# A change to a kernel

A Trainium2 kernel in raw Bass. Each change is traced through the code before it is run; then its result is given, and at the end why.

## The inputs

From the reference program:

~~~python
kernel_name = 'mk_gnn_resnorm_d2_gnn_r8_156d92'
~~~

The reference program's inputs, by name, type and shape:

~~~text
x: float32 [6250, 128]
src: int32 [106250]
dst: int32 [106250]
L0_gnn_W_in: float32 [128, 256]
L0_gnn_b_in: float32 [256]
L0_gnn_router_W: float32 [3, 512, 8]
L0_gnn_router_b: float32 [3, 8]
L0_gnn_weak_W: float32 [3, 4, 256, 256]
L0_gnn_weak_b: float32 [3, 4, 256]
L0_gnn_strong_W1: float32 [3, 4, 256, 512]
L0_gnn_strong_b1: float32 [3, 4, 512]
L0_gnn_strong_W2: float32 [3, 4, 512, 256]
L0_gnn_strong_b2: float32 [3, 4, 256]
L0_gnn_conf_W: float32 [3, 256, 1]
L0_gnn_conf_b: float32 [3, 1]
L0_gnn_W_out: float32 [256, 128]
L0_gnn_b_out: float32 [128]
L1_gnn_W1: float32 [128, 128]
L1_gnn_a_src1: float32 [4, 32]
L1_gnn_a_dst1: float32 [4, 32]
L1_gnn_b1: float32 [128]
L1_gnn_W2: float32 [128, 128]
L1_gnn_a_src2: float32 [1, 128]
L1_gnn_a_dst2: float32 [1, 128]
L1_gnn_b2: float32 [128]
~~~

## The kernel

This version passes the check below. Parts that the changes do not touch are left out, as marked.

~~~python
import concourse.bass as bass
from concourse import mybir
from contextlib import ExitStack
F32 = mybir.dt.float32
BF16 = mybir.dt.bfloat16
I32 = mybir.dt.int32
U32 = mybir.dt.uint32
ALU = mybir.AluOpType
ACT = mybir.ActivationFunctionType
AX = mybir.AxisListType
P = 128
N = 6250
E = 106250
GROUPS = -(-N // P)
NP = GROUPS * P
ET = 832
EP = ET * P
DUMMY = NP
IN, H, LAYERS = 128, 256, 3
LOOPS = 3750
NW, NS = 4, 4
NE = NW + NS
HEADS, HID = 4, 32
HC = HID + 1
GW = HEADS * HC + HEADS
SLOTS = 4
RING = 32
UNITS = RING // SLOTS
GSLOTS = 8
GUNITS = RING // GSLOTS
LEAST = 8
RUN = 64
COLS = GROUPS * RUN + RUN
MROW = 4 + RUN
# ... lines 35 to 50 stand in the diff
SCOLS = ET // SROWS
DCHUNK = 13
EARLY_X = 6
EARLY = FIRST_OF[TURNS - 2]
LOWEST = -1.5e38
DUMMY_SCORE = -1.0e38
EPS_LN = 1e-5
EPS_GAT = 1e-16
def w(eng, sem, value):
    if not (isinstance(value, int) and value <= 0):
        eng.wait_ge(sem, value)
def gnn_kernel(nc, x, src, dst, W_in, b_in, router_W, router_b, weak_W, weak_b, strong_W1, strong_b1,
               strong_W2, strong_b2, conf_W, conf_b, W_out, b_out, W1, a_src1, a_dst1, b1, W2, a_src2,
               a_dst2, b2, out):
    ctx = ExitStack()
    with ctx:
        def sb(name, shape, dt=F32):
            return ctx.enter_context(nc.sbuf_tensor(name, shape, dt))
        def sem(name):
            return ctx.enter_context(nc.semaphore(name))
        def dram(name, shape, dt=F32):
            return nc.dram_tensor(name, shape, dt, kind="Internal").ap()
        hidden_tab = [dram(f"hidden_tab{i}", [NP + 1, H if i else HP]) for i in range(LAYERS)]
        gat_tab = [dram(f"gat_tab{i}", [NP + 1, GW]) for i in range(2)]
        meta_tab = dram("meta_tab", [NP, MROW], I32)
        slot_tab = dram("slot_tab", [P, CAP], I32)
        place_tab = dram("place_tab", [P, CAP], I32)
        parts_tab = dram("parts_tab", [6, LAYERS * NW * H], BF16)
        PART_ROWS = (0, 32, 64)
        h_res = sb("h_res", [P, GROUPS, H])
        x_res = sb("x_res", [P, GROUPS, IN])
        perm = sb("perm", [P, GROUPS, 4], I32)
        rdeg = sb("rdeg", [P, GROUPS])
        self_on = sb("self_on", [P, GROUPS])
        loop_on = sb("loop_on", [P, GROUPS])
        loop_cap = sb("loop_cap", [P, GROUPS])
        ring = sb("ring", [P, RING, HP])
        spots = sb("spots", [P, 2 * RING], I32)
        stage = sb("stage", [P, 2, RING], I32)
        slot_at = sb("slot_at", [P, GROUPS + 1], I32)
        unit_at = sb("unit_at", [P, GROUPS + 1], I32)
        gunit_at = sb("gunit_at", [P, GROUPS + 1], I32)
        cum_full = sb("cum_full", [1, GROUPS + 1], I32)
        most_i = sb("most_i", [1, 1], I32)
        before_cut = sb("before_cut", [P, GROUPS + 1, SLOTS])
        gcut = sb("gcut", [P, GROUPS + 1])
        ad = [sb(f"ad{i}", [P, GROUPS, HEADS]) for i in range(2)]
        wbuf = sb("wbuf", [P, 10240])
        meta = wbuf[:, 0:GROUPS * MROW].bitcast(I32).rearrange("p (g k) -> p g k", k=MROW)
        run_raw = meta[:, :, 4:MROW]
        slots_sb = wbuf[:, GROUPS * MROW:GROUPS * MROW + COLS].bitcast(I32)
        dst_rows = wbuf[:, 0:GROUPS * P].rearrange("p (g e) -> p g e", e=P)
        d_at = GROUPS * MROW + COLS
        bucket1h = wbuf[:, d_at:d_at + GROUPS * P // 2].bitcast(BF16).rearrange("p (g b) -> p g b", b=P)
        wk_w = wbuf[:, 0:2048].rearrange("p (k n) -> p k n", k=2)
        w1_w = wbuf[:, 2048:6144].rearrange("p (k s n) -> p k s n", k=2, s=NS)
        w2_w = wbuf[:, 6144:10240].rearrange("p (c s n) -> p c s n", c=4, s=NS)
        from_cut = wbuf[:, GROUPS * GW:GROUPS * GW + GROUPS * GSLOTS].rearrange("p (g s) -> p g s", s=GSLOTS)
        to_cut = wbuf[:, GROUPS * (GW + GSLOTS):GROUPS * (GW + 2 * GSLOTS)].rearrange("p (g s) -> p g s", s=GSLOTS)
        gat_rows = h_res[:, :, 0:GW]
        own_score = h_res[:, :, GW:GW + HEADS]
        targets = h_res[:].rearrange("p g (c n) -> p (g c) n", n=GSLOTS * HEADS)
        iota = sb("iota", [P, P])
        iota_b = sb("iota_b", [P, P], BF16)
        ident = sb("ident", [P, P])
        ones_b = sb("ones_b", [P, P], BF16)
        ones_row = sb("ones_row", [1, P])
        dummy_score = sb("dummy_score", [1, HEADS])
        bias_all = sb("bias_all", [P, 2, LAYERS * NW * H // P])
        bias_parts_all = sb("bias_parts_all", [P, 3, 2, LAYERS * NW * H // P], BF16)
        z_at = d_at + GROUPS * P // 2
        hist = wbuf[0:GROUPS, z_at:z_at + 3 * P].rearrange("p (a n) -> p a n", n=P)
        row_pre = sb("row_pre", [GROUPS, 1])
        bucket = sb("bucket", [P, GROUPS], BF16)
        bkt_first = sb("bkt_first", [P, 1])
        zeros = wbuf[:, z_at + 3 * P:z_at + 4 * P]
        rank = sb("rank", [P, GROUPS])
        deg_p = sb("deg_p", [P, GROUPS])
        kmax = sb("kmax", [GROUPS, 1])
        most_f = sb("most_f", [1, 1])
# ... lines 131 to 136 left out
        room_x = [x_flat[:, i * TEAM * H:(i + 1) * TEAM * H] for i in range(6)]
# ... lines 138 to 157 left out
        h_team_t = sb("h_team_t", [P, 2, TEAM * P])
        agg_team_t = sb("agg_team_t", [P, 2, TEAM * P])
# ... lines 160 to 162 left out
        strong = [sb(f"strong{i}", [P, 4, TEAM * P]) for i in range(2)]
        weak = [sb(f"weak{i}", [P, NW, H]) for i in range(2)]
        scaled_d = sb("scaled_d", [P, TEAM, H])
# ... lines 166 to 176 left out
        rank_i = prep_room[:, 5 * P + GROUPS * 4:5 * P + GROUPS * 7].bitcast(I32).rearrange("p (a g) -> p a g", g=GROUPS)
# ... lines 178 to 198 left out
        logit = sb("logit", [P, TEAM, NE + 1])
        top = sb("top", [P, TEAM, 8])
        top_at = sb("top_at", [P, TEAM, 8], U32)
        top_f = sb("top_f", [P, TEAM, 2])
        ex_in = sb("ex_in", [P, TEAM, 2])
        ex = sb("ex", [P, TEAM, 2])
        gate_n = sb("gate_n", [P, TEAM, 4])
        gate_ab = sb("gate_ab", [P, 2, TEAM, NE])
        gates = sb("gates", [P, TEAM, NE])
        ln_st = sb("ln_st", [P, TEAM, 6])
# ... lines 209 to 248 left out
        agg_ready, tr_ready, tr_copied = sem("agg_ready"), sem("tr_ready"), sem("tr_copied")
# ... lines 250 to 407 left out
        def _(pool):
# ... lines 409 to 451 left out
            for g in range(GROUPS):
                pool.indirect_dma_start(out=meta_tab, out_offset=bass.IndirectOffsetOnAxis(ap=rank_i[:, 2, g:g + 1], axis=0),
# ... lines 454 to 461 left out
            with pool.If(most > RUN):
# ... lines 463 to 465 left out
                with pool.Fori(0, GROUPS) as g:
# ... lines 467 to 470 left out
                    with pool.Fori(c0, c1) as c:
                        pool.drain()
                        nc.gpsimd.tensor_scalar(long_off[:, 0:1], long_off[:, 0:1], float(E), None, ALU.min)
# ... lines 474 to 484 left out
                        nc.gpsimd.tensor_tensor(run_f[:, 0:1], run_f[:, 0:1], run_m[:, 0:1], ALU.mult)
                        pool.drain()
                        nc.gpsimd.tensor_scalar(long_raw[:], run_f[:, 0:1], float(DUMMY), None, ALU.add)
# ... lines 488 to 501 left out
            for r in range(LAYERS + 2):
# ... lines 503 to 533 left out
                if r == LAYERS - 1:
                    pool.wait_ge(ring_free, bodies * (UNITS * LAYERS) + UNITS)
                    pool.sem_inc(half_begun, 1)
                    pool.wait_ge(agg_ready, LAYERS * TURNS)
# ... lines 538 to 553 left out
        def _(dve):
# ... lines 555 to 557 left out
            nc.vector.memset(off_all[:, GROUPS:GROUPS + 1], float(E))
# ... lines 559 to 561 left out
            nc.vector.tensor_scalar(sample, sample, 7, None, ALU.logical_shift_right)
# ... lines 563 to 574 left out
            dve.drain().then_inc(s_tot, 1)
            dve.wait_ge(s_pre, 1)
            nc.vector.tensor_copy(row_pre[:], ps_sum[0:GROUPS, 256:257])
            dve.drain()
            nc.vector.scalar_tensor_tensor(hist[:, 2, :], hist[:, 1, :], row_pre[:], hist[:, 0, :], ALU.add, ALU.subtract)
            dve.drain().then_inc(s_off, 1)
            dve.wait_ge(s_offT, 1)
            nc.vector.tensor_scalar(row_f, ps_tr[:, P:P + GROUPS], -1.0, 0.0, ALU.add, ALU.max)
            dve.drain()
            nc.vector.tensor_copy(row_at, row_f)
            dve.drain().then_inc(s_rows, 1)
            def bias_parts(rows, parts):
                for nth, row in enumerate(PART_ROWS):
                    rest, part_of = rows[row:row + 1, :], parts[row:row + 1, :]
                    nc.vector.tensor_copy(part_of, rest)
                    for _ in range(nth):
                        dve.drain()
                        nc.vector.tensor_tensor(rest, rest, part_of, ALU.subtract)
                        dve.drain()
                        nc.vector.tensor_copy(part_of, rest)
            dve.wait_ge(s_par, 16 * PAR_DMAS)
            bias_parts(bias_in, in_parts)
            dve.drain().then_inc(s_in_parts, 1)
            nc.vector.tensor_copy(bias_parts_all[:, 0, :, :], bias_all[:])
            for nth in range(1, len(PART_ROWS)):
                dve.drain()
                nc.vector.tensor_tensor(bias_all[:], bias_all[:], bias_parts_all[:, nth - 1, :, :], ALU.subtract)
                dve.drain()
                nc.vector.tensor_copy(bias_parts_all[:, nth, :, :], bias_all[:])
            dve.drain().then_inc(s_parts, 1)
            for c, landed in enumerate(row_landed):
                those = slice(c * DCHUNK, min(c * DCHUNK + DCHUNK, GROUPS))
                count = min(DCHUNK, GROUPS - c * DCHUNK)
                dve.wait_ge(landed, 16 * count)
                nc.vector.tensor_tensor(dst_rows[:, those, :], dst_rows[:, those, :].bitcast(I32),
                                        nodes[:, those].unsqueeze(2).to_broadcast([P, count, P]), ALU.is_lt)
                dve.drain()
                nc.vector.tensor_reduce(in_row[:, those], dst_rows[:, those, :], AX.X, ALU.add)
                dve.drain()
                nc.vector.scalar_tensor_tensor(off_n[:, those], row_f[:, those], float(P), in_row[:, those], ALU.mult, ALU.add)
                dve.drain()
                nc.vector.tensor_copy(meta[:, those, 1], off_n[:, those])
                dve.drain().then_inc(s_first, 1)
            nc.vector.memset(slots_sb, DUMMY).then_inc(s_blank, 1)
            dve.wait_ge(s_next, 1)
            nc.vector.tensor_tensor(deg_n, ps_tr[:, 0:GROUPS], off_n, ALU.subtract)
            dve.drain()
            nc.vector.tensor_scalar(bucket[:], deg_n[:], float(P - 1), None, ALU.min)
            nc.vector.tensor_copy(meta[:, :, 2], deg_n[:])
            nc.vector.tensor_copy(meta[:, :, 0], nodes)
            nc.vector.tensor_scalar(meta[:, :, 3], nodes, float(HP), None, ALU.mult)
            nc.vector.tensor_scalar(row_i[:], row_i[:], 1, None, ALU.bitwise_and)
            dve.drain()
            nc.vector.tensor_copy(odd_rows[:], row_i[:])
            nc.vector.tensor_scalar(even_rows[:], row_i[:], 0.0, None, ALU.is_equal)
            nc.vector.tensor_tensor(bucket1h, iota_b[:].unsqueeze(1).to_broadcast([P, GROUPS, P]),
                                    bucket[:].unsqueeze(2).to_broadcast([P, GROUPS, P]), ALU.is_equal).then_inc(s_bkt, 1)
            dve.wait_ge(s_bsum, 1)
            nc.vector.tensor_copy(bkt_count[:], ps_sum[:, 0:GROUPS])
            dve.drain()
            nc.vector.tensor_tensor_scan(bkt_sum[:], bkt_count[:], zeros[:, 0:GROUPS], 0.0, ALU.add, ALU.add)
            dve.drain().then_inc(s_bscan, 1)
            dve.wait_ge(s_below, 1)
            nc.vector.tensor_tensor(bkt_first[:], ps_sum[:, 128:129], bkt_sum[:, GROUPS - 1:GROUPS], ALU.add)
            dve.drain()
            nc.vector.tensor_scalar(bkt_first[:], bkt_first[:], -1.0, float(NP), ALU.mult, ALU.add)
            dve.drain()
            nc.vector.scalar_tensor_tensor(bkt_base[:], bkt_sum[:], bkt_first[:], bkt_count[:], ALU.add, ALU.subtract)
            dve.drain().then_inc(s_base, 1)
            for g in range(0, GROUPS, BATCH):
                n = min(BATCH, GROUPS - g)
                own = (ps_gate, ps_moe)[g // BATCH % 2][:, 0:n * P].rearrange("p (a b) -> p a b", b=P)
                dve.wait_ge(s_own, g + n)
                dve.drain()
                nc.vector.tensor_tensor(sort_tmp[:, 0:n, :], own, bucket1h[:, g:g + n, :], ALU.mult).then_inc(s_rank, n)
                dve.drain()
                nc.vector.tensor_reduce(rank[:, g:g + n], sort_tmp[:, 0:n, :], AX.X, ALU.add)
            dve.drain()
            nc.vector.tensor_copy(rank_i[:, 0, :], rank[:])
            dve.drain()
# ... lines 655 to 662 stand in the diff
            runs = run_m.rearrange("p (g k) -> p g k", k=RUN)
            places = iota[:, 0:RUN].unsqueeze(1).to_broadcast([P, GROUPS, RUN])
            def each(a):
                return a.unsqueeze(2).to_broadcast([P, GROUPS, RUN])
            dve.wait_ge(s_perm, 16)
            nc.vector.tensor_copy(deg_p[:], meta[:, :, 2])
            nc.vector.tensor_copy(node, meta[:, :, 0])
            nc.vector.tensor_copy(perm[:], meta[:, :, 0:4])
            dve.drain()
            nc.vector.tensor_scalar(rdeg[:], deg_p[:], 1.0, None, ALU.max)
            nc.vector.tensor_scalar(last_at, deg_p[:], -1.0, None, ALU.add)
            nc.vector.tensor_scalar(loop_on[:], node, float(LOOPS), None, ALU.is_lt)
            dve.drain()
            nc.vector.reciprocal(rdeg[:], rdeg[:])
            nc.vector.tensor_scalar(node, node, float(-DUMMY), None, ALU.add)
            dve.wait_ge(s_h0s, GROUPS // 2 + 1)
            nc.vector.tensor_tensor(runs, places, each(last_at), ALU.is_equal)
            nc.vector.tensor_scalar(run_f.rearrange("p (g k) -> p g k", k=RUN), run_raw, float(-DUMMY), None, ALU.add)
            dve.drain()
            nc.vector.tensor_tensor(run_m, run_m, run_f, ALU.mult)
            dve.drain()
            nc.vector.tensor_reduce(last_at, runs, AX.X, ALU.add)
            dve.drain()
            nc.vector.tensor_tensor(self_on[:], last_at, node, ALU.is_equal)
            dve.drain()
            nc.vector.tensor_tensor(deg_p[:], deg_p[:], self_on[:], ALU.subtract)
            nc.vector.tensor_tensor(loop_on[:], loop_on[:], self_on[:], ALU.add)
            dve.drain().then_inc(s_degp, 1)
            nc.vector.tensor_tensor(runs, places, each(deg_p[:]), ALU.is_lt)
            nc.vector.tensor_copy(perm[:, :, 2], deg_p[:])
            nc.vector.tensor_scalar(loop_cap[:], loop_on[:], 0.0, None, ALU.is_gt)
            dve.drain()
            nc.vector.tensor_scalar(loop_cap[:], loop_cap[:], -0.5, -2.0 * LOWEST, ALU.add, ALU.mult)
            dve.wait_ge(s_degT, 1)
            nc.vector.tensor_reduce(kmax[:], ps_tr[0:GROUPS, 256:384], AX.X, ALU.max)
            dve.drain()
            nc.vector.tensor_scalar(kmax[:], kmax[:], float(LEAST), None, ALU.max)
            dve.drain().then_inc(s_kmax, 1)
            dve.wait_ge(s_cumP, 1)
            starts = ps_sum[:, 128:128 + GROUPS + 1]
            nc.vector.tensor_copy(slot_at[:], starts)
            nc.vector.tensor_scalar(cum_at[:], starts[0:1, :], float(COLS - RUN), None, ALU.min)
            nc.vector.tensor_reduce(most_f[:], ps_sum[0:1, 256:256 + GROUPS], AX.X, ALU.max)
            dve.drain()
            nc.vector.tensor_copy(most_i[:], most_f[:])
            nc.vector.tensor_scalar(unit_at[:], slot_at[:], SLOTS.bit_length() - 1, None, ALU.logical_shift_right)
            nc.vector.tensor_scalar(gunit_at[:], slot_at[:], GSLOTS.bit_length() - 1, None, ALU.logical_shift_right)
            nc.vector.tensor_scalar(cut_i[:, 0, :], slot_at[:], SLOTS - 1, None, ALU.bitwise_and)
            nc.vector.tensor_scalar(cut_i[:, 1, :], slot_at[:], GSLOTS - 1, None, ALU.bitwise_and)
            nc.vector.tensor_copy(cum_full[:, 0:GROUPS], slot_at[0:1, 0:GROUPS])
            nc.vector.tensor_scalar(cum_full[:, GROUPS:GROUPS + 1], starts[0:1, GROUPS:GROUPS + 1], float(RING), None, ALU.add)
            dve.drain()
            nc.vector.tensor_copy(cut_f[:], cut_i[:, 0, :])
            nc.vector.tensor_copy(gcut[:], cut_i[:, 1, :])
            nc.vector.tensor_scalar(cum_full[:, GROUPS:GROUPS + 1], cum_full[:, GROUPS:GROUPS + 1], RING.bit_length() - 1,
                                    RING.bit_length() - 1, ALU.logical_shift_right, ALU.logical_shift_left)
            dve.drain().then_inc(s_cum, 1)
            nc.vector.tensor_tensor(before_cut[:], iota[:, 0:SLOTS].unsqueeze(1).to_broadcast([P, GROUPS + 1, SLOTS]),
                                    cut_f[:].unsqueeze(2).to_broadcast([P, GROUPS + 1, SLOTS]), ALU.is_lt)
            nc.vector.tensor_tensor(run_f, run_f, run_m, ALU.mult)
            dve.drain()
            nc.vector.tensor_scalar(run_raw, run_f.rearrange("p (g k) -> p g k", k=RUN), float(DUMMY), None, ALU.add)
            dve.drain().then_inc(s_compact, 1)
            dve.wait_ge(s_blanked, 16)
            def compact(g):
                at = dve.value_load(cum_at[0:1, bass.ds(g, 1)], min_val=0, max_val=COLS - RUN)
                dve.wait_ge(s_compact, g + 1)
                nc.vector.tensor_scalar(slots_sb[:, bass.ds(at, RUN)], run_raw[:, bass.ds(g, 1), :].rearrange("p a k -> p (a k)"),
                                        0.0, None, ALU.add).then_inc(s_compact, 1)
            with dve.Fori(0, GROUPS // 2) as i:
                compact(i * 2)
            compact(GROUPS - 1)
            dve.drain().then_inc(s_slots, 1)
            total = all_slots(dve)
            all_of = total // SLOTS
            gall_of = total // GSLOTS
            used = dve.value_load(unit_at[0:1, GROUPS:GROUPS + 1], min_val=1, max_val=SMAX)
            gused = dve.value_load(gunit_at[0:1, GROUPS:GROUPS + 1], min_val=1, max_val=SMAX)
            def note_places(r, u):
                if r == 0:
                    nc.vector.tensor_copy(spots[:, bass.ds((u % (2 * UNITS)) * SLOTS, SLOTS)],
                                          ring[:, bass.ds((u % UNITS) * SLOTS, SLOTS), H].bitcast(I32))
            def aggregate(r, q, g, j):
                n = q + r * TURNS
                c0, c1 = span_of(dve, g, unit_at)
                def rows(u):
                    return ring[:, bass.ds((u % UNITS) * SLOTS, SLOTS), 0:H]
                first, last = all_of * r + c0, all_of * r + c1
                wide_s = wide.rearrange("p (s n) -> p s n", n=H)
                def slot(u, b):
                    return ring[:, bass.ds((u % UNITS) * SLOTS + b, 1), 0:H].rearrange("p s n -> p (s n)")
                nc.vector.tensor_scalar(from_cur[:], before_cut[:, bass.ds(g, 1), :].rearrange("p a s -> p (a s)"), -1.0, 1.0, ALU.mult, ALU.add)
                dve.drain()
                dve.wait_ge(arrived, first + 1)
                note_places(r, first)
                for b in range(SLOTS):
                    taken = nc.vector.tensor_scalar(wide_s[:, b, :], slot(first, b), from_cur[:, b:b + 1], None, ALU.mult)
                taken.then_inc(ring_free, 1)
                with dve.Fori(first + 1, last) as u:
                    dve.drain()
                    dve.wait_ge(arrived, u + 1)
                    note_places(r, u)
                    nc.vector.tensor_tensor(wide_s, wide_s, rows(u), ALU.add).then_inc(ring_free, 1)
                dve.drain()
                dve.wait_ge(arrived, last + 1)
                for b in range(SLOTS):
                    nc.vector.scalar_tensor_tensor(wide_s[:, b, :], slot(last, b),
                                                   before_cut[:, bass.ds(g + 1, 1), b:b + 1].rearrange("p a s -> p (a s)"), wide_s[:, b, :],
                                                   ALU.mult, ALU.add)
                dve.drain()
                nc.vector.scalar_tensor_tensor(wide[:, 0:H], h_res[:, bass.ds(g, 1), :].rearrange("p a n -> p (a n)"), self_on[:, bass.ds(g, 1)],
                                               wide[:, 0:H], ALU.mult, ALU.add)
                dve.drain()
                nc.vector.tensor_reduce(part[:], wide.rearrange("p (s n) -> p n s", n=H), AX.X, ALU.add)
                dve.drain()
                if j == 0:
                    w(dve, tr_ready, n * 2)
                return nc.vector.tensor_scalar(agg4[:, j, :], part[:], rdeg[:, bass.ds(g, 1)], None, ALU.mult)
# ... lines 781 to 802 left out
            def rank_experts(r, q, size, g):
# ... lines 804 to 807 left out
                nc.vector.tensor_scalar(ex_in[:, 0:size, 1], logit[:, 0:size, NE], -1.0, None, ALU.mult)
# ... lines 809 to 815 left out
                nc.vector.tensor_copy(top_f[:, 0:size, :], top_at[:, 0:size, 0:2])
            def weigh_experts(r, q, size):
                n = q + r * TURNS
                dve.drain()
                dve.wait_ge(exp_ready, n + 1)
                nc.vector.tensor_scalar(gate_n[:, 0:size, 0:2], ex[:, 0:size, :], 1.0, None, ALU.add)
                for k in range(2):
                    nc.vector.tensor_tensor(gate_ab[:, k, 0:size, :], iota[:, 0:NE].unsqueeze(1).to_broadcast([P, size, NE]),
                                            top_f[:, 0:size, k:k + 1].to_broadcast([P, size, NE]), ALU.is_equal)
                dve.drain()
                nc.vector.reciprocal(gate_n[:, 0:size, 0:2], gate_n[:, 0:size, 0:2])
                dve.drain()
                nc.vector.tensor_tensor(gate_n[:, 0:size, 2], gate_n[:, 0:size, 0], gate_n[:, 0:size, 1], ALU.mult)
                dve.drain()
                nc.vector.tensor_tensor(gate_n[:, 0:size, 3], gate_n[:, 0:size, 2], ex[:, 0:size, 0], ALU.mult)
                dve.drain()
                for k in range(2):
                    nc.vector.tensor_tensor(gate_ab[:, k, 0:size, :], gate_ab[:, k, 0:size, :],
                                            gate_n[:, 0:size, 2 + k:3 + k].to_broadcast([P, size, NE]), ALU.mult)
                dve.drain()
                nc.vector.tensor_tensor(gates[:, 0:size, :], gate_ab[:, 0, 0:size, :], gate_ab[:, 1, 0:size, :], ALU.add).then_inc(gates_ready, 1)
            def of_batch(b):
                return range(b * BATCH, min(b * BATCH + BATCH, GROUPS))
            def residual(q):
                those = range(FIRST_OF[q], FIRST_OF[q + 1])
                part_of = slice(those[0], those[-1] + 1)
                if those[0] < GSLOTS:
                    dve.wait_ge(ggathered[GUNITS - 1], 16 * GSLOTS)
                if those[-1] >= GSLOTS:
                    c = (those[-1] - GSLOTS) // (3 * BATCH)
                    dve.wait_ge(x_landed[c], 16 * min(3 * BATCH, GROUPS - GSLOTS - c * 3 * BATCH))
                dve.wait_ge(z_ready, q + 1)
                nc.vector.tensor_tensor(x_ring[:, part_of, :], h_res[:, part_of, 0:IN], x_ring[:, part_of, :], ALU.add)
                dve.drain()
                nc.vector.memset(gat_rows[:, part_of, 0:HEADS * HC].rearrange("p g (h c) -> p g h c", c=HC)[:, :, :, HID], 1.0)
                for g in those:
                    nc.vector.bn_stats(ln_st[:, g - those[0], :], x_ring[:, g, :])
                dve.drain()
                for g in those:
                    nc.vector.bn_aggr(ln_mv[:, g, :], ln_st[:, g - those[0], :])
            def variances(first, last):
                dve.drain()
                nc.vector.tensor_scalar(ln_r[:, 0, first:last], ln_mv[:, first:last, 1], EPS_LN, None, ALU.add).then_inc(var_ready, 1)
            def normalize(b):
                if b == 0:
                    dve.wait_ge(rstd_ready, 1)
                for g in of_batch(b):
                    nc.vector.tensor_scalar(x_ring[:, g, :], x_ring[:, g, :], ln_mv[:, g, 0:1], ln_r[:, 2, g:g + 1],
                                            ALU.subtract, ALU.mult).then_inc(x1_ready, 1)
            dve.wait_ge(s_hperm, 16 * GROUPS)
            for r in range(LAYERS):
                def step(q, t, rank_first=False, meanwhile=()):
                    size, before, after = SIZES[t], SIZES[t - 1] if t else 0, SIZES[t + 1] if t + 1 < TURNS else 0
                    g = q * TEAM + (FIRST_OF[t] - t * TEAM)
                    spare = list(meanwhile)
                    def gather_next(j):
                        if j < after:
                            done = aggregate(r, q + 1, q * TEAM + (FIRST_OF[t + 1] - t * TEAM + j), j)
                            if j == after - 1:
                                done.then_inc(agg_ready, 1)
                    def between():
                        if r == LAYERS - 1 and spare:
                            residual(spare.pop(0))
                    def tile(j):
                        return (FIRST_OF[t] + j + r * GROUPS) % 2
                    if not rank_first:
                        gather_next(0)
                    if t:
                        add_strong(r, q - 1, NS - 1, before, q * TEAM + (FIRST_OF[t - 1] - t * TEAM))
                    rank_experts(r, q, size, g)
                    weigh_experts(r, q, size)
                    add_weak(r, g, 0, tile(0))
                    if rank_first:
                        gather_next(0)
                        if t == TURNS - 2:
                            fill_up(r)
                    for s in range(1, NS):
                        gather_next(s)
                        between()
                        add_strong(r, q, s - 1, size, g)
# ... lines 896 to 902 stand in the diff
                    step(q, LOOP[0])
                for t in range(LOOP[1], TURNS):
                    step(t, t, True, meanwhile=range(0, 3) if t == TURNS - 1 else ())
                if r == LAYERS - 1:
                    for q in range(3, TURNS - 2):
                        residual(q)
                    variances(0, EARLY)
                add_strong(r, TURNS - 1, NS - 1, 1, GROUPS - 1)
            normalize(0)
            normalize(1)
            residual(TURNS - 2)
            residual(TURNS - 1)
            variances(EARLY, GROUPS)
            for b in range(2, BATCHES - 2):
                normalize(b)
            dve.wait_ge(rstd_ready, 2)
            normalize(BATCHES - 2)
            normalize(BATCHES - 1)
            dve.drain()
            nc.vector.tensor_copy(x_res[:], x_ring).then_inc(x_kept, 1)
            nc.vector.tensor_tensor(from_cut, iota[:, 0:GSLOTS].unsqueeze(1).to_broadcast([P, GROUPS, GSLOTS]),
                                    gcut[:, 0:GROUPS].unsqueeze(2).to_broadcast([P, GROUPS, GSLOTS]), ALU.is_lt)
            nc.vector.tensor_tensor(to_cut, iota[:, 0:GSLOTS].unsqueeze(1).to_broadcast([P, GROUPS, GSLOTS]),
                                    gcut[:, 1:GROUPS + 1].unsqueeze(2).to_broadcast([P, GROUPS, GSLOTS]), ALU.is_ge)
            dve.drain()
            nc.vector.tensor_scalar(from_cut, from_cut, 2.0 * DUMMY_SCORE, None, ALU.mult)
            nc.vector.tensor_scalar(to_cut, to_cut, 2.0 * DUMMY_SCORE, None, ALU.mult)
            dve.drain()
            def each_slot(a):
                return a.unsqueeze(3).to_broadcast([P, GROUPS, GSLOTS, HEADS])
            for k in range(2):
                r = LAYERS + k
                def lay_out():
                    dve.wait_ge(row_done, (k + 1) * GROUPS)
                    target = ad[k][:].unsqueeze(2).to_broadcast([P, GROUPS, GSLOTS, HEADS])
                    plain, last, first = (h_res[:, :, c * GSLOTS * HEADS:(c + 1) * GSLOTS * HEADS].rearrange("p g (s h) -> p g s h", h=HEADS)
                                          for c in (PLAIN, LAST, FIRST))
                    nc.vector.tensor_tensor(own_score, gat_rows[:, :, GW - HEADS:GW], ad[k][:], ALU.add)
                    nc.vector.tensor_copy(plain, target)
                    nc.vector.tensor_tensor(last, target, each_slot(to_cut), ALU.add)
                    nc.vector.tensor_tensor(first, target, each_slot(from_cut), ALU.add)
                    dve.drain()
                    nc.vector.scalar_tensor_tensor(own_score, own_score, 0.2, own_score, ALU.mult, ALU.max)
                    dve.drain()
                    nc.vector.tensor_tensor(own_score, own_score, loop_cap[:].unsqueeze(2).to_broadcast([P, GROUPS, HEADS]), ALU.min)
                    dve.wait_ge(table_done, 16 * (STORES + k * GBATCHES))
                    nc.vector.tensor_tensor(gat_rows[:, :, 0:HEADS * HC], gat_rows[:, :, 0:HEADS * HC],
                                            loop_on[:].unsqueeze(2).to_broadcast([P, GROUPS, HEADS * HC]), ALU.mult)
                    dve.drain()
                def rows_of(unit):
                    return ring[:, bass.ds(unit % GUNITS * GSLOTS, GSLOTS), 0:GW]
                def score_unit(unit, at):
                    dve.wait_ge(garrived, unit + 1)
                    nc.vector.tensor_tensor(score[:, 0:GSLOTS, :], rows_of(unit)[:, :, GW - HEADS:GW],
                                            targets[:, bass.ds(at, 1), :].rearrange("p a (s h) -> p (a s) h", h=HEADS), ALU.add)
                def begin(g):
                    nc.vector.tensor_copy(score[:, GSLOTS, :], own_score[:, bass.ds(g, 1), :].rearrange("p a h -> p (a h)"))
                def leaky():
                    nc.vector.scalar_tensor_tensor(score[:, 0:GSLOTS, :], score[:, 0:GSLOTS, :], 0.2, score[:, 0:GSLOTS, :], ALU.mult, ALU.max)
                def highest():
                    nc.vector.tensor_reduce(m_new[:], score[:].rearrange("p s h -> p h s"), AX.X, ALU.max)
                def shift():
                    nc.vector.tensor_tensor(shifted[:], score[:], m_new[:].unsqueeze(1).to_broadcast([P, GSLOTS + 1, HEADS]), ALU.subtract)
                    dve.drain().then_inc(shift_ready, 1)
                def sums(g):
                    return h_res[:, bass.ds(g, 1), 0:HEADS * HC].rearrange("p a n -> p (a n)")
                def weigh(count, unit, g, frees=True):
                    p = ps_gate[:, 0:(GSLOTS + 1) * HEADS].rearrange("p (s h) -> p s h", h=HEADS)
                    dve.wait_ge(p_ready, count)
                    nc.vector.tensor_tensor(terms[:, GSLOTS, :, :], sums(g).rearrange("p (h c) -> p h c", c=HC),
                                            p[:, GSLOTS, :].unsqueeze(2).to_broadcast([P, HEADS, HC]), ALU.mult)
                    last = nc.vector.tensor_tensor(terms[:, 0:GSLOTS, :, :], rows_of(unit)[:, :, 0:HEADS * HC].rearrange("p s (h c) -> p s h c", c=HC),
                                                   p[:, 0:GSLOTS, :].unsqueeze(3).to_broadcast([P, GSLOTS, HEADS, HC]), ALU.mult)
                    if frees:
                        last.then_inc(gring_free, 1)
                def add_up(g):
                    nc.vector.tensor_reduce(sums(g), terms.rearrange("p s h c -> p (h c) s"), AX.X, ALU.add)
                base = gall_of * k
                seen_of = (gused + GROUPS) * k
                def first_turn():
# ... lines 983 to 1019 left out
                def finish(b):
# ... lines 1021 to 1029 left out
                    nc.vector.tensor_tensor(y.rearrange("p (j h c) -> p j h c", h=HEADS, c=HID), total[:, :, :, 0:HID],
                                            rden.unsqueeze(3).to_broadcast([P, GBATCH, HEADS, HID]), ALU.mult)
# ... lines 1032 to 1054 left out
                    nc.vector.tensor_tensor(x_res[:, those, :], rows, gln_r[:, 2, :].unsqueeze(2).to_broadcast([P, GBATCH, P]), ALU.mult)\
# ... lines 1056 to 1076 left out
        def _(act):
# ... lines 1078 to 1174 left out
            for r in range(LAYERS):
                def step(q, t):
                    size, before = SIZES[t], SIZES[t - 1] if t else 0
                    def at(k):
                        return q * TEAM + (FIRST_OF[k] - t * TEAM)
# ... lines 1180 to 1204 left out
                    if t and r == LAYERS - 1:
                        take_z(q - 1, before, (q - 1) * TEAM + (FIRST_OF[t - 1] - (t - 1) * TEAM))
# ... lines 1207 to 1215 left out
                for t in range(LOOP[0]):
                    step(t, t)
                with act.Fori(LOOP[0], LOOP[1]) as q:
                    step(q, LOOP[0])
                for t in range(LOOP[1], TURNS):
# ... lines 1221 to 1304 left out
        def _(pe):
# ... lines 1306 to 1392 left out
            def turn_agg(r, q, size):
                n = q + r * TURNS
                w(pe, relu_ready, n * 16)
                pe.wait_ge(agg_ready, n + 1)
# ... lines 1397 to 1437 left out
            def turn_state(q, done, size, relus):
                pe.wait_ge(hout_ready, done + 1)
# ... lines 1440 to 1444 left out
            def project(done, size):
                pe.wait_ge(houtT_copied, done * 2 + 2)
# ... lines 1447 to 1453 left out
            for r in range(LAYERS):
                def step(q, t):
                    size, before = SIZES[t], SIZES[t - 1] if t else 0
                    g = q * TEAM + (FIRST_OF[t] - t * TEAM)
# ... lines 1458 to 1490 left out
                for t in range(LOOP[0]):
                    step(t, t)
                with pe.Fori(LOOP[0], LOOP[1]) as q:
                    step(q, LOOP[0])
                for t in range(LOOP[1], TURNS):
# ... lines 1496 to 1561 left out
~~~

## The check

Each version is built for the chip and then run in the instruction-level simulator with its race detector on. The run must end, and the outputs must be finite and agree with the reference within bounds. A version can fail by a data race, a semaphore race, a deadlock, NaN or inf, wrong values, a read of memory that it has not written, or a refusal by the build. The simulator fills memory that was never written with NaN and refuses most reads of bytes that still belong to an earlier tile.

## Change 1, to the kernel above

~~~diff
--- before.py
+++ after.py
@@ -35,16 +35,17 @@
 HP = H + 1
 SMAX = E + GROUPS * LEAST + 2 * RING
 CAP = SMAX + RUN
+STRIDE = 12
 BATCH = 4
 GBATCH = 7
 GBATCHES = GROUPS // GBATCH
 CHUNKS = H // (GSLOTS * HEADS)
 PLAIN, LAST, FIRST = 5, 6, 7
 TEAM = 4
-SIZES = (1, 2) + (TEAM,) * 10 + (3, 2, 1)
+SIZES = (TEAM,) * 12 + (1,)
 TURNS = len(SIZES)
 FIRST_OF = tuple(sum(SIZES[:t]) for t in range(TURNS + 1))
-LOOP = (3, 11)
+LOOP = (1, 11)
 BATCHES = -(-GROUPS // BATCH)
 STORES = 2 * TURNS + BATCHES
 SROWS = 64
@@ -655,8 +656,14 @@
             nc.vector.tensor_scalar(rank_i[:, 1, :], rank_i[:, 0, :], P - 1, None, ALU.bitwise_and)
             nc.vector.tensor_scalar(rank_i[:, 0, :], rank_i[:, 0, :], 7, None, ALU.logical_shift_right)
             dve.drain()
-            nc.vector.tensor_scalar(rank_i[:, 0, :], rank_i[:, 0, :], -1.0, float(GROUPS - 1), ALU.mult, ALU.add)
+            nc.vector.tensor_scalar(rank_i[:, 0, :], rank_i[:, 0, :], 1.0, float(STRIDE), ALU.add, ALU.mult)
             nc.vector.tensor_scalar(rank_i[:, 1, :], rank_i[:, 1, :], float(GROUPS), None, ALU.mult)
+            dve.drain()
+            nc.vector.tensor_scalar(rank_i[:, 2, :], rank_i[:, 0, :], float(-(-(1 << 16) // GROUPS)), None, ALU.mult)
+            dve.drain()
+            nc.vector.tensor_scalar(rank_i[:, 2, :], rank_i[:, 2, :], 16, None, ALU.logical_shift_right)
+            dve.drain()
+            nc.vector.scalar_tensor_tensor(rank_i[:, 0, :], rank_i[:, 2, :], float(-GROUPS), rank_i[:, 0, :], ALU.mult, ALU.add)
             dve.drain()
             nc.vector.tensor_tensor(rank_i[:, 2, :], rank_i[:, 0, :], rank_i[:, 1, :], ALU.add)
             dve.drain().then_inc(s_meta, 1)
@@ -896,7 +903,9 @@
                         if s < size:
                             dve.drain()
                             add_weak(r, g, s, tile(s))
-                aggregate(r, 0, 0, 0).then_inc(agg_ready, 1)
+                for j in range(SIZES[0]):
+                    done = aggregate(r, 0, j, j)
+                done.then_inc(agg_ready, 1)
                 for t in range(LOOP[0]):
                     step(t, t)
                 with dve.Fori(LOOP[0], LOOP[1]) as q:
~~~

### Trace

1. The hunks in order.
 - Constants: `STRIDE = 12` is new. `SIZES` becomes twelve 4s and a 1, `TURNS` goes from 15 to 13, and `LOOP` becomes (1, 11). `FIRST_OF`, `STORES` and `EARLY` follow.
 - Rank hunk: `rank_i[:, 0, :]` is a new group number, with `rank_i[:, 2, :]` as scratch. The scatter index into `meta_tab` changes.
 - Layer start: four aggregates write `agg4[:, 0..3, :]`, with one `agg_ready` increment.

2. Sizes. GROUPS = 49 and 12·4 + 1 = 49. `FIRST_OF` is 0, 4, ..., 44, 48, 49. No turn exceeds TEAM = 4, so `agg4`, `logit` and `ln_st` keep their shapes.

3. Is the new group number a permutation? Block b = rank >> 7 runs 0..48, and `1.0, float(STRIDE), ALU.add, ALU.mult` gives 12(b+1), from 12 to 588. The multiplier is ceil(65536/49) = 1338.
 - b = 0: 12·1338 = 16056, shifted to 0, so the group is 12.
 - b = 3: 48·1338 = 64224, shifted to 0, so the group is 48.
 - b = 4: 60·1338 = 80280, shifted to 1, so the group is 11.
 - b = 48: 588·1338 = 786744, shifted to 12, and 588 − 588 = 0.
 
 The excess is 26/(65536·49) per unit, at most 0.0048 at 588, below 1/49, so no quotient rounds up wrongly. All products lie below 2^24, where the Trainium skill's Vector page says the fp32 ALU is exact. 12 and 49 are coprime, so the groups are 0..48 once each, and partition·49 + group stays in 0..6271.

4. Operands and order in that hunk. The multiply writes row 2 after a drain behind row 0's write. A drain precedes the shift, another precedes the `scalar_tensor_tensor` that reads rows 2 and 0, and the existing drain precedes the final add. The shift is separate from the arithmetic and works on int32. The immediates of the arithmetic ops are floats, as in neighbouring lines. Rows 0..2 exist in the `p (a g)` view. The pool reads row 2 in its scatter, behind the `s_meta` increment that follows the last write. Legal and ordered.

5. Does any code need degree to rise with the group? Formerly group = 48 − b; now degrees are mixed. `compact(g)` walks g upward and writes 64 columns at `cum_at[g]`. A later group overwrites the earlier tail, and entries past each degree become DUMMY through `run_m`. If a small group follows a large one, its start is still the large group's start plus its width, so no live slot is lost while widths are at most 64. The branch for `most > RUN` covers all groups, but its body is left out. `kmax` is at least LEAST = 8, so each group spans at least two 4-slot units and one 8-slot unit, as `first + 1 .. last` wants. The same blocks are summed, so the total is unchanged. The lowest block, holding any zero-degree padding, still lands in group 0. Order is not relied on in the printed lines.

6. Layer start, r = 0. `aggregate(r, 0, j, j)` runs for j = 0..3 after `dve.wait_ge(s_hperm, 16 * GROUPS)`. Each waits for `arrived` at its own units. Each frees its first and middle units; the next call frees the shared last one. Ring progress is therefore what it was when these groups were split over turns. Can consecutive calls clash on `from_cur`, `wide` or `part`? The tail op of one call touches only `agg4`, `part` and `rdeg`. The next writes `from_cur`, last read many drains ago, then drains before writing `wide`. `part` is rewritten after further drains.

7. Is `agg4` free at r = 1? j = 0 waits `tr_ready` for n·2 = 26, all 13 turns of layer 0. j = 1..3 follow on the in-order queue. Only j = 3's last op increments `agg_ready`, with drains behind the earlier writes, just as `gather_next` does. The aliases of `agg4` are in omitted lines.

8. Count of `agg_ready`: one at layer start, then one in each of steps 0..11, where `after` > 0. That gives 13 per layer and 39 in all. The pool waits `LAYERS * TURNS` = 39, and PE waits n + 1, up to 39. They agree.

9. Turns by hand.
 - t = 0: size 4, no `before`, after 4; gathers groups 4..7.
 - Loop q = 1: t = 1, g = 4 + (4 − 4) = 4, before 4, previous group base 0; gathers 8..11.
 - q = 5: g = 20, gathers 24..27.
 - q = 10: g = 40, gathers 44..47.
 - t = 11: g = 44, after 1; gathers 48, then `fill_up` as t equals TURNS − 2.
 - t = 12: g = 48, size 1, before 4.
 
 The closing `add_strong(r, TURNS - 1, NS - 1, 1, GROUPS - 1)` still fits. Inside the loop `tile(j)` is (4 + j + 49r) % 2, and q moves g by 4, so the parity holds.

10. Does entering the loop at q = 1 send a negative wait? `w` guards only Python ints, so a register value such as q − 2 would be unguarded. The printed PE waits are `n * 16` and `n + 1`, and DVE's is n·2: none negative. `if t` is true at t = 1, and the act step prints only t − 1 lookbacks. Waits in the omitted act, PE and sync bodies cannot be checked.

11. Residuals. In the last step, s = 1..3 runs `residual(0)`, `(1)` and `(2)`: groups 0..3, 4..7 and 8..11. The third now waits `x_landed[0]` for 16·12, where previously groups 3..6 waited only on `ggathered`. Could that hang? The pool's printed gates are its `ring_free` wait and `agg_ready` at 39, both met in step 11 before this wait. The loads themselves are left out, yet nothing printed ties them to later DVE work. `residual(3..10)` covers 12..43. `variances(0, 44)` and `normalize(0..10)` cover groups 0..43, exactly matched. `residual(11)` covers 44..47 with c = 3 and count min(12, 5) = 5. `residual(12)` covers 48, and `variances(44, 49)` precedes batches 11 and 12. Each full team from group 8 on lies in one 12-group chunk, so the single wait suffices.

12. `z_ready` in step 12 is needed up to 3, and after it up to 11 for `residual(3..10)` and up to 13 for `residual(11)` and `residual(12)`. Act's step takes z of q − 1, so z of turn 10 is taken in step 11. No cycle appears. `STORES` = 26 + 13 = 39 follows `TURNS`; its increments are unseen.

13. Weighing. The remainder arithmetic is exact, counts follow the symbols, and each hard-coded 1 or 3 still fits. The riskiest new access is the early write of `agg4[:, 1..3, :]`, closed by `w(dve, tr_ready, n * 2)` at j = 0 from r = 1 on. Residual doubt lies in omitted loop waits starting at q = 1 and in the earlier `x_landed[0]` wait, where a hang would be the likeliest failure. The forecast is a pass.

Verdict before the run: it passes the check (chance of passing: 77 in 100).

### Result

The version passed the check. It also gave the right result on a Trainium2 chip.

## Why change 1 passed

A near version deadlocked:

~~~text
DeadlockException: Deadlock detected!
simulate(): machine quiescent with 41 timeline(s) still parked — deadlock:
  core 0 I-15178: parked on SemWait { wait: SyncWait { sync_type: semaphore, id: 186, ant_name: Some("top_ready"), wait_mode: sem_ge_imm, wait_value: Some(1), wait_reg: None }, receive_overhead_ns: 8 }
  core 0 I-1785: parked on SemWait { wait: SyncWait { sync_type: semaphore, id: 175, ant_name: Some("ring_free"), wait_mode: sem_ge_reg, wait_value: None, wait_reg: Some("Pool_tmp_1782") }, receive_overhead_ns: 8 }
[cut]
~~~

From that version to this one:

~~~diff
--- before.py
+++ after.py
@@ -904,5 +904,7 @@
                             dve.drain()
                             add_weak(r, g, s, tile(s))
-                aggregate(r, 0, 0, 0).then_inc(agg_ready, 1)
+                for j in range(SIZES[0]):
+                    done = aggregate(r, 0, j, j)
+                done.then_inc(agg_ready, 1)
                 for t in range(LOOP[0]):
                     step(t, t)
~~~

The easiest break is the handover between the layer start and the steps. With `SIZES` opening at TEAM, `gather_next` in step 0 works on `FIRST_OF[1]`, groups 4 to 7, so only the code before the steps can aggregate groups 0 to 3. `for j in range(SIZES[0]):` with `aggregate(r, 0, j, j)` does so. Each call increments `ring_free` for its first and middle units, and its last unit is the next group's first.

The near version kept `aggregate(r, 0, 0, 0)`. Nothing then consumed groups 1 to 3 (at least 8 slots, two units, each), yet `agg_ready` was still incremented once. The ring holds 8 units. Its message shows a wait on `ring_free` against a Pool register and a wait for `top_ready` of 1. Likely Pool could not refill unfreed units, while DVE stood in `gather_next(0)`, which precedes `rank_experts` in step 0, waiting for `arrived` of group 4. The DVE park is not in the printed part of the message.

The rule comes from the code: every unit that Pool loads must be freed once, in group order. The new group numbers also hold: 12 and 49 are coprime, and the multiplier 1338 gives exact quotients up to 588.

The trace in hindsight. The forecast was right. Steps 6, 8 and 9 decided it: four calls cover groups 0 to 3, step 0 gathers 4 to 7, and `agg_ready` reaches 13 per layer and 39 in all.

Step 10 is false in "The printed PE waits are `n * 16` and `n + 1`". PE also prints `hout_ready, done + 1` and `houtT_copied, done * 2 + 2`, and the values passed as `done` stand in left-out lines. The same step's "DVE's is n·2" is incomplete too: DVE also prints `dve.wait_ge(exp_ready, n + 1)`, which is never negative.

Step 10's doubt about waits on entering the loop at q = 1, step 11's about the earlier `x_landed[0]` wait, and step 7's about aliases of `agg4` rested on left-out lines. The simulator pass settles these for the checker; the chip run gave the right result. Step 13 ranked the `agg4` write as riskiest, while the near version broke on ring units.

To carry over. When the first team of a software pipeline grows, check that the prologue consumes every group before the first one that the steps gather, and frees its ring units. A completion count that still balances does not show this.
